# A change to a kernel

A Trainium2 kernel in Tile for eight cores. Each change is traced through the code before it is run; then its result is given, and at the end why.

## The reference

~~~python
import numpy as np
import jax
import jax.numpy as jnp
def _softmax(x, axis=-1):
    return jax.nn.softmax(x, axis=axis)
def _gelu(x):
    return jax.nn.gelu(x, approximate=True)
def _silu(x):
    return jax.nn.silu(x)
def _sigmoid(x):
    return jax.nn.sigmoid(x)
def _layernorm(x, axis=-1, eps=1e-05):
    m = jnp.mean(x, axis=axis, keepdims=True)
    v = jnp.var(x, axis=axis, keepdims=True)
    return (x - m) / jnp.sqrt(v + eps)
def _scatter_add(tgt, idx, src, axis=0):
    return tgt.at[idx].add(src)
def _segment_sum(src, seg, n):
    return jax.ops.segment_sum(src, seg, n)
kernel_name = 'mk_prb_d1_jaxref_r8_5e7d71'
def setup_float32(seed: int=0):
    np.random.seed(seed)
    _w = jnp.asarray
    def _L0_attn_setup():
        import jax, jax.numpy as jnp
        import numpy as np
        key = jax.random.key(0)
        ks = jax.random.split(key, 5)
        B, S, D = (1, 512, 256)
        H, Dh = (16, 128)
        scale = 1.0 / np.sqrt(D).astype(np.float32)
        return {'x': jax.random.normal(ks[0], (B, S, D), dtype=jnp.float32), 'W_K': jax.random.normal(ks[1], (H, Dh, D), dtype=jnp.float32) * scale, 'W_Q': jax.random.normal(ks[2], (H, Dh, D), dtype=jnp.float32) * scale, 'W_V': jax.random.normal(ks[3], (H, Dh, D), dtype=jnp.float32) * scale, 'W_O': jax.random.normal(ks[4], (D, H * Dh), dtype=jnp.float32) * scale}
    _L0_attn_in = _L0_attn_setup()
    def _L0_ffn_setup():
        import jax, jax.numpy as jnp
        import numpy as np
        B, S, D, H = (4, 256, 256, 1024)
        def fwht(x):
            orig_shape = x.shape
            n = orig_shape[-1]
            x = x.reshape(-1, n)
            h = 1
            while h < n:
                xb = x.reshape(-1, n // (2 * h), 2, h)
                a = xb[:, :, 0, :]
                b = xb[:, :, 1, :]
                x = jnp.stack([a + b, a - b], axis=2).reshape(-1, n)
                h *= 2
            scale = jnp.asarray(1.0 / np.sqrt(n), dtype=x.dtype)
            return (x * scale).reshape(orig_shape)
        key = jax.random.key(0)
        kx, k1, k2, k3 = jax.random.split(key, 4)
        x = jax.random.normal(kx, (B, S, D), dtype=jnp.float32)
        W1 = jax.random.normal(k1, (H, D), dtype=jnp.float32) * (1.0 / np.sqrt(D))
        W2 = jax.random.normal(k2, (D, H), dtype=jnp.float32) * (1.0 / np.sqrt(H))
        W3 = jax.random.normal(k3, (H, D), dtype=jnp.float32) * (1.0 / np.sqrt(D))
        return {'x': x, 'W1': W1, 'W2': W2, 'W3': W3}
    _L0_ffn_in = _L0_ffn_setup()
    _d = {'L0_attn_x': _L0_attn_in['x'], 'L0_attn_W_K': _L0_attn_in['W_K'], 'L0_attn_W_Q': _L0_attn_in['W_Q'], 'L0_attn_W_V': _L0_attn_in['W_V'], 'L0_attn_W_O': _L0_attn_in['W_O'], 'L0_ffn_W1': _L0_ffn_in['W1'], 'L0_ffn_W2': _L0_ffn_in['W2'], 'L0_ffn_W3': _L0_ffn_in['W3']}
    _x0 = _d['L0_attn_x']
    _d['L0_attn_x'] = jax.random.normal(jax.random.fold_in(jax.random.key(0), 1), (1, 2048, 256), dtype=_x0.dtype)
    del _x0
    return _d
def reference_float32(L0_attn_x, L0_attn_W_K, L0_attn_W_Q, L0_attn_W_V, L0_attn_W_O, L0_ffn_W1, L0_ffn_W2, L0_ffn_W3):
    def _L0_attn_ref(x, W_K, W_Q, W_V, W_O):
        import jax, jax.numpy as jnp
        import numpy as np
        b, pos, d_model = x.shape
        d_head = W_K.shape[1]
        k = jnp.einsum('ihd,bpd->biph', W_K, x)
        q = jnp.einsum('ihd,bpd->biph', W_Q, x)
        v = jnp.einsum('ihd,bpd->biph', W_V, x)
        scores = jnp.einsum('biph,biqh->biqp', k, q)
        mask = jnp.tril(jnp.ones((pos, pos), dtype=x.dtype))
        masked = scores * mask - jnp.float32(10000000000.0) * (1.0 - mask)
        attn = jax.nn.softmax(masked / jnp.sqrt(jnp.float32(d_head)), axis=-1)
        z = jnp.einsum('biqp,biph->biqh', attn, v)
        z_flat = jnp.transpose(z, (0, 2, 1, 3)).reshape(b, pos, -1)
        out = jnp.einsum('df,bqf->bqd', W_O, z_flat)
        return out
    def _L0_ffn_ref(x, W1, W2, W3):
        import jax, jax.numpy as jnp
        import numpy as np
        B, S, D, H = (4, 256, 256, 1024)
        def fwht(x):
            orig_shape = x.shape
            n = orig_shape[-1]
            x = x.reshape(-1, n)
            h = 1
            while h < n:
                xb = x.reshape(-1, n // (2 * h), 2, h)
                a = xb[:, :, 0, :]
                b = xb[:, :, 1, :]
                x = jnp.stack([a + b, a - b], axis=2).reshape(-1, n)
                h *= 2
            scale = jnp.asarray(1.0 / np.sqrt(n), dtype=x.dtype)
            return (x * scale).reshape(orig_shape)
        up_gate = jnp.einsum('bsd,hd->bsh', x, W1)
        up_lin = jnp.einsum('bsd,hd->bsh', x, W3)
        hidden = jax.nn.silu(up_gate) * up_lin
        hidden = fwht(hidden)
        out = jnp.einsum('bsh,dh->bsd', hidden, W2)
        return out
    x = L0_attn_x
    xn = _layernorm(x, axis=-1)
    x = x + _L0_attn_ref(xn, L0_attn_W_K, L0_attn_W_Q, L0_attn_W_V, L0_attn_W_O) + _L0_ffn_ref(xn, L0_ffn_W1, L0_ffn_W2, L0_ffn_W3)
    return x
_drawn_inputs = setup_float32
def setup_float32(seed=0):
    import zlib
    import numpy as np
    out = dict(_drawn_inputs(seed))
    spreads = {}
    factors = {}
    for name, (base, spread) in spreads.items():
        noise = np.random.default_rng([zlib.crc32(name.encode()), seed]).standard_normal(out[name].shape)
        drawn = base * np.exp(spread * noise) if base else spread * noise
        out[name] = jnp.asarray(drawn.astype(out[name].dtype))
    for name, factor in factors.items():
        out[name] = (out[name] * factor).astype(out[name].dtype)
    return out
def setup_inputs():
    return {k: jnp.asarray(v).astype(jnp.bfloat16) for k, v in setup_float32(0).items()}
def reference(**inputs):
    out = reference_float32(**{k: v.astype(jnp.float32) for k, v in inputs.items()})
    return jax.tree.map(lambda v: v.astype(jnp.bfloat16), out)
~~~

## The kernel

This version passes the check below.

~~~python
import numpy as np
import ml_dtypes
import concourse.bass as bass
from concourse import mybir
from concourse.masks import make_identity
_ALL = ("core_a", "core_b", "hbm")
def input_shard_spec():
    return {
        "L0_attn_W_K": (_ALL, None, None),
        "L0_attn_W_Q": (_ALL, None, None),
        "L0_attn_W_V": (_ALL, None, None),
        "L0_attn_W_O": (None, _ALL),
        "L0_ffn_W1": (_ALL, None),
        "L0_ffn_W3": (_ALL, None),
    }
ACT = mybir.ActivationFunctionType
OP = mybir.AluOpType
AX = mybir.AxisListType
BF = mybir.dt.bfloat16
F32 = mybir.dt.float32
GROUPS = [list(range(8))]
NCH = 4
LOOK = 3
RL_MIN, RL_MAX = 1e-18, 1e18
PE, DVE, ACTE, POOL, SP = "PE", "DVE", "ACT", "POOL", "SP"
class _Plan:
    DELAY = {PE: 200, ACTE: 125, DVE: 150, POOL: 130, SP: 0, "IN": 0}
    TICK, PHASE, NEED = 3413.3, 1570.0, 3060
    def __init__(self, slots, filler, fill_until):
        self.ops, self.writers, self.users, self.slot_of = [], {}, {}, {}
        self.slots, self.filler, self.fill_until = slots, filler, fill_until
    def add(self, eng, dur, prio, fn, r=(), w=(), alloc=None, extra=0):
        opts = eng if isinstance(eng, dict) else {eng: dur}
        i = len(self.ops)
        deps = set()
        for name in r:
            deps.update(self.writers[name])
        for name in w:
            deps.update(self.writers.get(name, ()))
            self.writers.setdefault(name, []).append(i)
        for name in set(r) | set(w):
            self.users.setdefault(name, []).append(i)
        self.ops.append((opts, prio, fn, deps, alloc, extra))
        return i
    def run(self):
        n = len(self.ops)
        end, on = [None] * n, [None] * n
        free = {}
        held = {tag: [None] * k for tag, k in self.slots.items()}
        left = set(range(n))
        order = []
        cols = {}
        def tick(t):
            return int((t - self.PHASE) // self.TICK)
        def rate(t):
            k = tick(t)
            if cols.get(k - 1, 0) < self.NEED:
                return 1.2
            return 1.95 if cols.get(k - 2, 0) >= self.NEED else 2.4
        def slot_times(tags, eng):
            for tag in tags:
                for k, name in enumerate(held[tag]):
                    t = 0
                    if name is not None:
                        us = self.users[name]
                        if any(end[u] is None for u in us):
                            continue
                        t = max(end[u] + (self.DELAY[on[u]] if on[u] != eng else 0) for u in us)
                    yield t, tag, k
        while left:
            cand = {}
            for i in left:
                opts, prio, fn, deps, alloc, extra = self.ops[i]
                if any(end[d] is None for d in deps):
                    continue
                best = None
                for eng, dur in opts.items():
                    t = free.get(eng, 0)
                    for d in deps:
                        lat = self.ops[d][5] + (self.DELAY[on[d]] if on[d] != eng else (110 if eng != PE else 0))
                        t = max(t, end[d] + lat)
                    if alloc:
                        st = min(slot_times(alloc[0], eng), default=None)
                        if st is None:
                            continue
                        t = max(t, st[0])
                    if best is None or t + dur < best[0]:
                        best = (t + dur, t, eng)
                if best:
                    cand.setdefault(best[2], []).append((best[1], prio, i))
            assert cand, "no op can start"
            pick = None
            for eng, c in cand.items():
                t0 = min(c)[0]
                b = min((x for x in c if x[0] <= t0 + (30 if eng == PE else 80)), key=lambda x: (x[1], x[0]))
                if pick is None or b[0] < pick[0][0]:
                    pick = (b, eng)
            (t, _, i), eng = pick
            opts, prio, fn, deps, alloc, extra = self.ops[i]
            dur = opts[eng]
            if eng == PE:
                at = free.get(PE, 0)
                while t < self.fill_until and t - at > 150 + 128 / rate(at):
                    room = min(slot_times(self.filler[0], PE), default=None)
                    if room is None or room[0] > at:
                        break
                    order.append((at, -1, (room[1], room[2]), PE))
                    cols[tick(at)] = cols.get(tick(at), 0) + 128
                    at += 128 / rate(at) + 3
                cols[tick(t)] = cols.get(tick(t), 0) + dur
                dur = dur / rate(t)
            if alloc:
                st = min(slot_times(alloc[0], eng))
                held[st[1]][st[2]] = alloc[1]
                self.slot_of[alloc[1]] = (st[1], st[2])
            free[eng] = end[i] = t + dur
            on[i] = eng
            left.remove(i)
            order.append((t, i, None, eng))
        order.sort(key=lambda o: (o[0], o[1]))
        self.order = [(t, i, eng, (end[i] - t) if i >= 0 else 0) for t, i, s, eng in order]
        out = []
        for t, i, s, eng in order:
            if i < 0:
                out.append(lambda s=s: self.filler[1](s))
            elif len(self.ops[i][0]) > 1:
                out.append(lambda f=self.ops[i][2], eng=eng: f(eng))
            else:
                out.append(self.ops[i][2])
        return out, max(end)
def _hadamard(n):
    h = np.ones((1, 1), np.float32)
    while h.shape[0] < n:
        h = np.block([[h, h], [h, -h]])
    return h
def kernel(tc, ins, outs):
    nc = tc.nc
    x, out = ins["L0_attn_x"], outs[0]
    x_t = x.rearrange("b (n p) d -> p (b n) d", p=128)
    out_t = out.rearrange("b (n p) d -> p (b n) d", p=128)
    scale = float(1.0 / np.sqrt(128.0))
    had = nc.inline_tensor((_hadamard(128) / 64.0).astype(ml_dtypes.bfloat16))
    signs = nc.inline_tensor(
        np.array([[(-1.0) ** (r >> 2 & 1), (-1.0) ** (r >> 1 & 1), (-1.0) ** (r & 1)] for r in range(8)], np.float32)
    )
    with (
        tc.sbuf_pool(name="const", bufs=1) as cp,
        tc.psum_pool(name="ps", bufs=1) as pp,
    ):
        xt = cp.tile([128, 4, 256], BF, name="xt")
        xo = cp.tile([128, 2, 256], BF, name="xo")
        wqk = cp.tile([128, 2, 2, 256], BF, name="wqk")
        wv = cp.tile([128, 2, 256], BF, name="wv")
        w13 = cp.tile([128, 2, 256], BF, name="w13")
        wo = cp.tile([128, 2, 256], BF, name="wo")
        w2 = cp.tile([128, 2, 1024], BF, name="w2")
        hadt = cp.tile([128, 128], BF, name="hadt")
        sg = cp.tile([128, 3], F32, name="sg")
        nc.sync.dma_start(out=xt[:, 0:2], in_=x_t[:, 0:2])
        nc.scalar.dma_start(out=xt[:, 2:4], in_=x_t[:, 2:4])
        nc.sync.dma_start(out=wqk[:, 0], in_=ins["L0_attn_W_K"].rearrange("h k d -> k h d"))
        nc.scalar.dma_start(out=wqk[:, 1], in_=ins["L0_attn_W_Q"].rearrange("h k d -> k h d"))
        nc.scalar.dma_start(out=wv[:], in_=ins["L0_attn_W_V"].rearrange("h k d -> k h d"))
        pid = nc.sync.partition_id()
        x_r = x.rearrange("b (c r p) d -> (b c) r p d", c=4, p=64)
        for c, lo, sl in ((1, 0, 0), (2, 64, 0), (3, 0, 1)):
            nc.sync.dma_start(
                out=xo[lo : lo + 64, sl], in_=x_r[c, bass.ds(pid, 1)].rearrange("r p d -> (r p) d")
            )
        nc.sync.dma_start(out=w13[:, 0], in_=ins["L0_ffn_W1"][:, :])
        nc.sync.dma_start(out=w13[:, 1], in_=ins["L0_ffn_W3"][:, :])
        nc.sync.dma_start(out=sg[:], in_=signs[bass.ds(pid, 1), :].broadcast_to([128, 3]))
        nc.sync.dma_start(out=w2[:], in_=ins["L0_ffn_W2"].rearrange("(a p) f -> p a f", p=128))
        nc.sync.dma_start(out=wo[:], in_=ins["L0_attn_W_O"].rearrange("(a p) f -> p a f", p=128))
        nc.sync.dma_start(out=hadt[:], in_=had[:, :])
        pieces = [(2 * j, 2) for j in range(7)] + [(14, 1), (15, 1)]
        rx = {}
        for t0, n in pieces:
            f = n * 32
            e = 256 // f
            rx[t0] = cp.tile([128, 9, f], BF, name=f"rx{t0}")
            xv = x.rearrange("b (t p) (e k) -> p (b t) e k", p=128, e=e)
            nc.sync.dma_start(
                out=rx[t0][:, 8:9, :],
                in_=xv[:, bass.ds(pid // e + t0, 1), bass.ds(pid % e, 1), :].rearrange("p t e k -> p (t e) k"),
            )
        ident = cp.tile([128, 128], BF, name="ident")
        make_identity(nc, ident[:])
        mask = cp.tile([128, 128], BF, name="mask")
        nc.gpsimd.memset(mask[:], 1.0)
        nc.gpsimd.affine_select(
            out=mask[:], in_=mask[:], compare_op=OP.is_ge, fill=0.0, base=0, pattern=[[1, 128]], channel_multiplier=-1
        )
        vaug = cp.tile([128, 16, 2, 129], BF, name="vaug")
        nc.gpsimd.memset(vaug[:, :, :, 128:129], 1.0)
        warm = cp.tile([128, 512], BF, name="warm")
        nc.vector.memset(warm[:], 0.0)
        xn0 = cp.tile([128, 4, 256], BF, name="xn0")
        xno = cp.tile([128, 2, 256], BF, name="xno")
        xs = cp.tile([128, 3, 2, 64], BF, name="xs")
        xnt0 = cp.tile([128, 2, 512], BF, name="xnt0")
        xnt = [None] + [cp.tile([128, 2, 512], BF, name=f"xnt{c}") for c in range(1, NCH)]
        def xT(c, a, t0, n):
            return (xnt[c] if c else xnt0)[:, a, t0 : t0 + n]
        kq = [cp.tile([128, 2, 2048], BF, name=f"kq{h}") for h in range(2)]
        ht = cp.tile([128, 2048], BF, name="ht")
        wT = [cp.tile([128, 2, 2, 128], BF, name=f"wT{i}") for i in range(2)]
        wvT = cp.tile([128, 2, 2, 128], BF, name="wvT")
        w13T = cp.tile([128, 2, 2, 128], BF, name="w13T")
        woT = cp.tile([128, 2, 256], BF, name="woT")
        w2t1 = cp.tile([128, 2, 512], F32, name="w2t1")
        w2t2 = cp.tile([128, 2, 256], F32, name="w2t2")
        w2c = cp.tile([128, 2, 128], BF, name="w2c")
        w2cT = cp.tile([128, 256], BF, name="w2cT")
        w2p = cp.tile([128, 256], BF, name="w2p")
        part = {t0: cp.tile([128, n, 256], BF, name=f"part{t0}") for t0, n in pieces}
        base15 = cp.tile([128, 256], F32, name="base15")
        z_n = [[cp.tile([128, 128], BF, name=f"zn{h}_{t}") for t in range(16)] for h in range(2)]
        rl = cp.tile([128, 16, 2], F32, name="rl")
        stats = [cp.tile([128, 6], F32, name=f"stats{t}") for t in range(6)]
        mv0 = [cp.tile([128, 2, 2], F32, name=f"mv0{c}") for c in range(3)]
        rstd0 = [cp.tile([128, 2], F32, name=f"rstd0{c}") for c in range(3)]
        epst = cp.tile([128, 1], F32, name="epst")
        dum = cp.tile([128, 2], F32, name="dum")
        nc.gpsimd.memset(epst[:], 1e-5)
        NSLOT = {"s": 3, "z": 3, "p": 2, "pt": 6, "zt": 2, "th": 2, "gg": 2}
        SLOT = {}
        for tag in ("s", "z", "p"):
            for k in range(NSLOT[tag]):
                SLOT[tag, k] = pp.tile([128, 512], F32, name=f"{tag}{k}")
        for tag, dt in (("pt", BF), ("zt", BF), ("th", F32), ("gg", F32)):
            for k in range(NSLOT[tag]):
                SLOT[tag, k] = cp.tile([128, 512], dt, name=f"{tag}{k}")
        ANY = ("p", "s", "z")
        def filler(s):
            nc.tensor.matmul(SLOT[s][:, 0:128], warm[:, 0:128], warm[:, 0:128], start=True, stop=True)
        P = _Plan(NSLOT, (ANY, filler), 24000)
        def T(name):
            return SLOT[P.slot_of[name]]
        def Tb(name):
            return T(name)[:].bitcast(BF)
        def src(name, t):
            P.add("IN", 0, 0, lambda: None, w=[name], extra=t)
        def act(n):
            return 51 + int(n * 0.833)
        def dve(n, bf=False):
            return 66 + int(n * (0.52 if bf else 1.04))
        def copy(n, prio, dst, get, r, w, bf=False, only=None):
            def go(eng):
                (nc.scalar.copy if eng == ACTE else nc.vector.tensor_copy)(dst() if callable(dst) else dst, get())
            opts = {ACTE: act(n), DVE: dve(n, bf)}
            if only:
                P.add(only, opts[only], prio, lambda: go(only), r=r, w=w)
            else:
                P.add(opts, 0, prio, go, r=r, w=w)
        for name, t in [
            ("x0", 2400), ("x1", 2900), ("wk", 3300), ("wq", 3700), ("wv", 4100), ("xo", 5000), ("w13", 5800),
            ("sg", 6200), ("w2", 7900), ("wo", 8200), ("had", 8500), ("rx", 10500),
            ("const", 2000), ("warm", 600),
        ]:
            src(name, t)
        P.add(ACTE, 1400, -100, lambda: nc.scalar.activation(dum[:, 0:1], warm[:, 0:1], ACT.Sqrt), r=["warm"], w=["sq"])
        def ln(g):
            src_t, dst_t = (xt, xn0) if g < 2 else (xo, xno)
            rows = [(2 * g + k, 2 * (g % 2) + k, 64 if g == 2 and k == 1 else 128) for k in range(2)]
            if g == 2:
                nc.gpsimd.memset(mv0[2][:], 1.0)
            for i, k, m in rows:
                P.add(
                    DVE, 335, -90 + i, lambda i=i, k=k, m=m: nc.vector.bn_stats(stats[i][0:m], src_t[0:m, k]),
                    r=[("x0", "x1", "xo")[g]], w=[f"st{i}"],
                )
            for i, k, m in rows:
                P.add(
                    DVE, 75, -90 + i,
                    lambda i=i, m=m: nc.vector.bn_aggr(mv0[g][0:m, i % 2], stats[i][0:m]), r=[f"st{i}"], w=[f"mv{i}"],
                )
            P.add(
                ACTE, 188, -100 + g,
                lambda: nc.scalar.activation(rstd0[g][:], mv0[g][:, :, 1], ACT.Sqrt, bias=epst[:]),
                r=[f"mv{2 * g}", f"mv{2 * g + 1}", "sq"], w=[f"sd{g}"],
            )
            P.add(DVE, 81, -100 + g, lambda: nc.vector.reciprocal(rstd0[g][:], rstd0[g][:]), r=[f"sd{g}"], w=[f"rs{g}"])
            for i, k, m in rows:
                P.add(
                    DVE, 256, -100 + g,
                    lambda i=i, k=k, m=m: nc.vector.tensor_scalar(
                        dst_t[0:m, k], src_t[0:m, k], mv0[g][0:m, i % 2, 0:1], rstd0[g][0:m, i % 2 : i % 2 + 1],
                        op0=OP.subtract, op1=OP.mult,
                    ),
                    r=[f"rs{g}", f"mv{i}"], w=[f"xn{i}"],
                )
        def xtrans(g):
            def tr():
                p = Tb(f"tp0{g}")
                for k in range(2):
                    for a in range(2):
                        nc.tensor.transpose(
                            p[:, a * 256 + k * 128 : a * 256 + (k + 1) * 128],
                            xn0[:, 2 * g + k, a * 128 : (a + 1) * 128],
                            ident[:],
                        )
            P.add(PE, 512, -100 + g, tr, r=[f"xn{2 * g}", f"xn{2 * g + 1}", "const"], w=[f"tp0{g}"], alloc=(ANY, f"tp0{g}"))
            copy(
                512, -100 + g, xnt0[:, :, g * 256 : (g + 1) * 256],
                lambda: Tb(f"tp0{g}")[:, 0:512].rearrange("p (a t) -> p a t", a=2), [f"tp0{g}"], [f"xnt0{g}"], bf=True,
            )
        def own_trans():
            def tr():
                p = Tb("tpo")[:, 0:384].rearrange("p (c a t) -> p a c t", c=3, a=2)
                for a in range(2):
                    sl = slice(a * 128, (a + 1) * 128)
                    nc.tensor.transpose(p[:, a, 0:2], xno[:, 0, sl], ident[:])
                    nc.tensor.transpose(p[:, a, 2], xno[0:64, 1, sl], ident[0:64, 0:64])
            P.add(PE, 384, -98, tr, r=["xn4", "xn5", "const"], w=["tpo"], alloc=(ANY, "tpo"))
            copy(384, -98, xs[:].rearrange("p c a t -> p (c a t)"), lambda: Tb("tpo")[:, 0:384], ["tpo"], ["xs"], bf=True)
        def gather():
            cm = tc.collective(replica_groups=GROUPS, shared_outs=[xnt[c][:] for c in range(1, NCH)], sems=3)
            P.add(POOL, 50, -99, lambda: CC.setdefault("x", cm.__enter__()), w=["enx"], extra=1000)
            def ag(c):
                cc = CC["x"]
                inc = sum(
                    cc.remote_dma_broadcast_einops(
                        xnt[c][:, a].rearrange("p (r t) -> p r t", r=8), xs[:, c - 1, a],
                        remote_sem=cc.sems[c - 1], repeat="R p t -> S p R t",
                    )
                    for a in range(2)
                )
                cc.wait_inc(cc.sems[c - 1], inc, acquire=[xnt[c][:]])
                if c == 3:
                    cm.__exit__(None, None, None)
            for c in range(1, NCH):
                P.add(
                    POOL, 80, -98, lambda c=c: ag(c), r=["enx", "xs"] + ([f"xnt{c - 1}0"] if c > 1 else []),
                    w=[f"xnt{c}0", f"xnt{c}1"], extra=1700 if c == 1 else 600,
                )
        CC = {}
        for g in range(3):
            ln(g)
        for g in range(2):
            xtrans(g)
        own_trans()
        gather()
        def wtrans(name, blocks, srcs, prio, n, dst, out_name, only=None, tags=ANY):
            def tr():
                p = Tb(name)
                for b, ap in blocks:
                    nc.tensor.transpose(p[:, b * 128 : (b + 1) * 128], ap, ident[:])
            P.add(PE, 128 * len(blocks), prio, tr, r=srcs + ["const"], w=[name], alloc=(tags, name))
            copy(n, prio, dst, lambda: Tb(name)[:, 0:n], [name], [out_name], bf=True, only=only)
        for w, nm in enumerate(("wk", "wq")):
            wtrans(
                f"{nm}p", [(h * 2 + a, wqk[:, w, h, a * 128 : (a + 1) * 128]) for h in range(2) for a in range(2)],
                [nm], -95 + w, 512, wT[w][:].rearrange("p h a k -> p (h a k)"), f"{nm}T", only=ACTE,
            )
        P.add(
            ACTE, 1380, -79, lambda: nc.scalar.activation(dum[:, 1:2], warm[:, 0:1], ACT.Exp),
            r=["sd0", "sd1", "sd2"], w=["ex"],
        )
        wtrans(
            "wvp", [(a * 2 + h, wv[:, h, a * 128 : (a + 1) * 128]) for h in range(2) for a in range(2)],
            ["wv"], -58, 512, wvT[:].rearrange("p a h k -> p (a h k)"), "wvT",
        )
        wtrans(
            "w13p", [(w * 2 + a, w13[:, w, a * 128 : (a + 1) * 128]) for w in range(2) for a in range(2)],
            ["w13"], -30, 512, w13T[:].rearrange("p w a k -> p (w a k)"), "w13T",
        )
        def proj_kq0(g, h, prio):
            nm = f"kq0{g}{h}"
            def go():
                p = T(nm)
                for w in range(2):
                    for a in range(2):
                        nc.tensor.matmul(
                            p[:, w * 256 : (w + 1) * 256], wT[w][:, h, a], xT(0, a, g * 256, 256),
                            start=(a == 0), stop=(a == 1),
                        )
            P.add(PE, 1024, prio, go, r=["wkT", "wqT", f"xnt0{g}"], w=[nm], alloc=(ANY, nm))
            copy(
                512, prio, kq[h][:, :, g * 256 : (g + 1) * 256], lambda: T(nm)[:].rearrange("p (w t) -> p w t", w=2),
                [nm], [f"k{h}_{g}", f"q{h}_{g}"],
            )
        def proj_kq(c, w, h, prio):
            nm = f"{'kq'[w]}{h}c{c}"
            def go():
                p = T(nm)
                for a in range(2):
                    nc.tensor.matmul(p[:], wT[w][:, h, a], xT(c, a, 0, 512), start=(a == 0), stop=(a == 1))
            P.add(PE, 1024, prio, go, r=[("wkT", "wqT")[w], f"xnt{c}0"], w=[nm], alloc=(("p",), nm))
            copy(
                512, prio, kq[h][:, w, c * 512 : (c + 1) * 512], lambda: T(nm)[:], [nm], [f"{'kq'[w]}{h}_{2 * c}", f"{'kq'[w]}{h}_{2 * c + 1}"]
            )
        def proj_v(c, j, prio):
            nm = f"v{c}_{j}"
            def go():
                p = T(nm + "p")
                for i in range(2):
                    t = 2 * j + i
                    for a in range(2):
                        nc.tensor.matmul(
                            p[:, i * 256 : (i + 1) * 256],
                            xT(c, a, t * 128, 128),
                            wvT[:, a].rearrange("p h k -> p (h k)"),
                            start=(a == 0),
                            stop=(a == 1),
                        )
            P.add(
                PE, 1024, prio, go, r=["wvT", f"xnt{c}{j}"], w=[nm + "p"], alloc=(ANY if c == 0 else ("p",), nm + "p")
            )
            t0 = 4 * c + 2 * j
            copy(
                512, prio, vaug[:, t0 : t0 + 2, :, 0:128],
                lambda: T(nm + "p")[:].rearrange("p (t h k) -> p t h k", t=2, h=2), [nm + "p"], [nm],
            )
        def ffn_up(c, prio):
            def up(w):
                def go():
                    p = T(f"f{w}_{c}")
                    for a in range(2):
                        nc.tensor.matmul(p[:], w13T[:, w, a], xT(c, a, 0, 512), start=(a == 0), stop=(a == 1))
                P.add(
                    PE, 1024, prio, go, r=["w13T", f"xnt{c}0", f"xnt{c}1"], w=[f"f{w}_{c}"],
                    alloc=(ANY if c == 0 else ("p",), f"f{w}_{c}"),
                )
            up(0)
            up(1)
            P.add(
                ACTE, 478, prio, lambda: nc.scalar.activation(T(f"th{c}")[:], T(f"f0_{c}")[:], ACT.Tanh, scale=0.5),
                r=[f"f0_{c}", "ex"], w=[f"th{c}"], alloc=(("th",), f"th{c}"),
            )
            P.add(
                DVE, 602, prio,
                lambda: nc.vector.scalar_tensor_tensor(
                    T(f"gg{c}")[:], T(f"th{c}")[:], 1.0, T(f"f0_{c}")[:], op0=OP.add, op1=OP.mult
                ),
                r=[f"th{c}", f"f0_{c}"], w=[f"gg{c}"], alloc=(("gg",), f"gg{c}"),
            )
            P.add(
                DVE, 602, prio, lambda: nc.vector.tensor_tensor(ht[:, c * 512 : (c + 1) * 512], T(f"gg{c}")[:], T(f"f1_{c}")[:], op=OP.mult),
                r=[f"gg{c}", f"f1_{c}"], w=[f"ht{c}"],
            )
        def weights2(prio):
            def stt(dur, dst, hi, s, lo, r, w):
                P.add(
                    DVE, dur, prio,
                    lambda: nc.vector.scalar_tensor_tensor(dst, hi, sg[:, s : s + 1], lo, op0=OP.mult, op1=OP.add),
                    r=r, w=w,
                )
            stt(1196, w2t1[:], w2[:, :, 512:1024], 0, w2[:, :, 0:512], ["w2", "sg"], ["w2t1"])
            stt(663, w2t2[:], w2t1[:, :, 256:512], 1, w2t1[:, :, 0:256], ["w2t1"], ["w2t2"])
            stt(396, w2c[:], w2t2[:, :, 128:256], 2, w2t2[:, :, 0:128], ["w2t2"], ["w2c"])
            wtrans(
                "wop", [(h * 2 + a, wo[:, a, h * 128 : (h + 1) * 128]) for h in range(2) for a in range(2)],
                ["wo"], prio, 512, woT[:].rearrange("p h d -> p (h d)"), "woT", tags=("p",),
            )
            wtrans("w2pp", [(a, w2c[:, a]) for a in range(2)], ["w2c"], prio, 256, w2cT[:], "w2cT", tags=("p",))
            P.add(
                PE, 256, prio + 1,
                lambda: nc.tensor.matmul(T("w2pq")[:, 0:256], hadt[:], w2cT[:], start=True, stop=True),
                r=["w2cT", "had"], w=["w2pq"], alloc=(("p",), "w2pq"),
            )
            copy(256, prio + 1, w2p[:], lambda: T("w2pq")[:, 0:256], ["w2pq"], ["w2p"])
        steps = []
        for j in range(7):
            for h in range(2):
                steps.append((h, [(2 * j, 2 * j, 2, 0), (2 * j + 1, 2 * j + 1, 1, 256)]))
                for u in range(j):
                    steps.append((h, [(2 * u, 2 * j, 2, 0), (2 * u + 1, 2 * j, 2, 256)]))
        for t in (14, 15):
            for h in range(2):
                ks = list(range(t, -1, -1))
                while ks:
                    n = 4 if len(ks) > 4 or h == 0 or t == 14 else (len(ks) + 1) // 2
                    steps.append((h, [(k, t, 1, 128 * i) for i, k in enumerate(ks[:n])]))
                    ks = ks[n:]
        total, done = {}, {}
        for h, blocks in steps:
            for k, q, nq, off in blocks:
                for i in range(nq):
                    total[h, q + i] = total.get((h, q + i), 0) + 1
        def attention(i):
            h, blocks = steps[i]
            n = max(off + 128 * nq for k, q, nq, off in blocks)
            def s_mm():
                sp = T(f"s{i}")
                for k, q, nq, off in blocks:
                    nc.tensor.matmul(
                        sp[:, off : off + 128 * nq],
                        kq[h][:, 0, k * 128 : (k + 1) * 128],
                        kq[h][:, 1, q * 128 : (q + nq) * 128],
                        start=True,
                        stop=True,
                    )
            P.add(
                PE, n, i - LOOK, s_mm,
                r=list({f"k{h}_{k // 2}" for k, _, _, _ in blocks} | {f"q{h}_{q // 2}" for _, q, _, _ in blocks}),
                w=[f"s{i}"], alloc=(("s",), f"s{i}"),
            )
            P.add(
                ACTE, act(n), i - LOOK,
                lambda: nc.scalar.activation(T(f"pt{i}")[:, 0:n], T(f"s{i}")[:, 0:n], ACT.Exp, scale=scale),
                r=[f"s{i}", "ex"], w=[f"pt{i}"], alloc=(("pt",), f"pt{i}"),
            )
            dg = [off // 128 for k, q, nq, off in blocks if k == q]
            if dg:
                def msk():
                    d = T(f"pt{i}")[:].rearrange("p (b q) -> p b q", b=4)[:, dg[0] : dg[-1] + 1 : 2, :]
                    nc.vector.tensor_tensor(d, d, mask[:].unsqueeze(1).broadcast_to([128, len(dg), 128]), op=OP.mult)
                P.add(DVE, 202 if len(dg) == 2 else 130, i - LOOK, msk, r=[f"pt{i}", "const"], w=[f"pt{i}"])
            for t in sorted({q + a for _, q, nq, _ in blocks for a in range(nq)}):
                pv = [(k, off + 128 * (t - q)) for k, q, nq, off in blocks if q <= t < q + nq]
                first = (h, t) not in done
                done[h, t] = done.get((h, t), 0) + len(pv)
                last = done[h, t] == total[h, t]
                nm = f"z{h}_{t}"
                def go(pv=pv, first=first, last=last, nm=nm):
                    for b, (k, off) in enumerate(pv):
                        nc.tensor.matmul(
                            T(nm)[:, 0:129],
                            T(f"pt{i}")[:, off : off + 128],
                            vaug[:, k, h],
                            start=(first and b == 0),
                            stop=(last and b == len(pv) - 1),
                        )
                P.add(
                    PE, 129 * len(pv), i, go, r=[f"pt{i}"] + [f"v{k // 4}_{k // 2 % 2}" for k, _ in pv], w=[nm],
                    alloc=(("z",), nm) if first else None,
                )
                if last:
                    zdone(h, t, nm, i)
        def zdone(h, t, nm, prio):
            P.add(
                DVE, 71, prio, lambda: nc.vector.reciprocal(rl[:, t, h : h + 1], T(nm)[:, 128:129]), r=[nm], w=[f"rl{h}{t}"]
            )
            if (h, t) == (1, 15):
                copy(128, prio, z_n[h][t][:], lambda: T(nm)[:, 0:128], [nm], [f"zn{h}{t}"], only=ACTE)
                return
            def norm(eng):
                if eng == ACTE:
                    nc.scalar.activation(z_n[h][t][:], T(nm)[:, 0:128], ACT.Copy, scale=rl[:, t, h : h + 1])
                else:
                    nc.vector.tensor_scalar(z_n[h][t][:], T(nm)[:, 0:128], rl[:, t, h : h + 1], None, op0=OP.mult)
            P.add({DVE: 258, ACTE: 251}, 0, prio, norm, r=[nm, f"rl{h}{t}"], w=[f"zn{h}{t}"])
        def zt_block(nm, blocks, prio, only=None):
            def tr():
                for b, (h, t) in enumerate(blocks):
                    nc.tensor.transpose(Tb(nm + "p")[:, b * 128 : (b + 1) * 128], z_n[h][t][:], ident[:])
            n = 128 * len(blocks)
            P.add(PE, n, prio, tr, r=[f"zn{h}{t}" for h, t in blocks], w=[nm + "p"], alloc=(("p",), nm + "p"))
            def ev(eng):
                (nc.scalar.copy if eng == ACTE else nc.vector.tensor_copy)(T(nm)[:, 0:n], Tb(nm + "p")[:, 0:n])
            opts = {ACTE: act(n), DVE: dve(n, True)}
            if only:
                opts = {only: opts[only]}
            P.add(
                opts, 0, prio, ev if len(opts) > 1 else (lambda: ev(only)), r=[nm + "p"], w=[nm], alloc=(("zt",), nm)
            )
        def out_piece(t0, n, prio):
            c = t0 // 4
            zt = f"zt{t0}"
            zt_block(zt, [(h, t0 + q) for h in range(2) for q in range(n)], prio)
            def go():
                for q in range(n):
                    o = T(f"po{t0}")[:, q * 256 : (q + 1) * 256]
                    t = t0 + q
                    nc.tensor.matmul(o, ht[:, t * 128 : (t + 1) * 128], w2p[:], start=True, stop=False)
                    for h in range(2):
                        b = h * n + q
                        nc.tensor.matmul(o, T(zt)[:, b * 128 : (b + 1) * 128], woT[:, h], start=False, stop=(h == 1))
            P.add(PE, 768 * n, prio, go, r=[zt, f"ht{c}", "w2p", "woT"], w=[f"po{t0}"], alloc=(("p",), f"po{t0}"))
            copy(
                256 * n, prio, part[t0][:].rearrange("p q d -> p (q d)"), lambda: T(f"po{t0}")[:, 0 : 256 * n],
                [f"po{t0}"], [f"part{t0}"],
            )
        def out_last(p0, p1):
            zt_block("zt15a", [(0, 15)], p0)
            def base():
                o = T("po15a")[:, 0:256]
                nc.tensor.matmul(o, ht[:, 1920:2048], w2p[:], start=True, stop=False)
                nc.tensor.matmul(o, T("zt15a")[:, 0:128], woT[:, 0], start=False, stop=True)
            P.add(PE, 512, p0, base, r=["zt15a", "ht3", "w2p", "woT"], w=["po15a"], alloc=(("p",), "po15a"))
            copy(256, p0, base15[:], lambda: T("po15a")[:, 0:256], ["po15a"], ["base15"])
            zt_block("zt15b", [(1, 15)], p1, only=ACTE)
            P.add(
                PE, 256, p1,
                lambda: nc.tensor.matmul(T("po15b")[:, 0:256], T("zt15b")[:, 0:128], woT[:, 1], start=True, stop=True),
                r=["zt15b", "woT"], w=["po15b"], alloc=(("p",), "po15b"),
            )
            P.add(
                DVE, 335, p1,
                lambda: nc.vector.scalar_tensor_tensor(
                    part[15][:, 0], T("po15b")[:, 0:256], rl[:, 15, 1:2], base15[:], op0=OP.mult, op1=OP.add
                ),
                r=["po15b", "rl115", "base15"], w=["part15"],
            )
        sm = {t0: cp.tile([128, 32 * n], BF, name=f"sm{t0}") for t0, n in pieces}
        fin = {t0: cp.tile([128, 8, 32 * n], BF, name=f"fin{t0}") for t0, n in pieces}
        def x_enter(t0, n):
            outs_ = [rx[t0][:, 0:8, :], fin[t0][:]] + ([flags[:]] if t0 == 15 else [])
            CC[t0] = tc.collective(replica_groups=GROUPS, shared_outs=outs_, sems=len(outs_))
            CC[t0, 0] = CC[t0].__enter__()
        def x_a2a(t0, n):
            cc = CC[t0, 0]
            r = rx[t0][:, 0:8, :]
            inc = cc.remote_dma_broadcast_einops(
                r, part[t0][:].rearrange("p q d -> p (q d)"), remote_sem=cc.sems[0], rearrange="R p (S f) -> S p R f"
            )
            cc.wait_inc(cc.sems[0], inc, acquire=[r])
        def x_flags(t0, n):
            cc = CC[t0, 0]
            inc = cc.remote_dma_broadcast_einops(flags[:], okm[:], remote_sem=cc.sems[2], repeat="R p f -> S p R f")
            cc.wait_inc(cc.sems[2], inc, acquire=[flags[:]])
        def x_sum(t0, n):
            with nc.allow_low_precision("sum of eight bf16 partials and the residual, rounded once"):
                nc.vector.tensor_reduce(sm[t0][:], rx[t0][:].rearrange("p r f -> p f r"), axis=AX.X, op=OP.add)
        def x_ag(t0, n):
            cc = CC[t0, 0]
            inc = cc.remote_dma_broadcast_einops(
                fin[t0][:], sm[t0][:], remote_sem=cc.sems[1], repeat="R p f -> S p R f"
            )
            cc.wait_inc(cc.sems[1], inc, acquire=[fin[t0][:]])
            CC[t0].__exit__(None, None, None)
        def x_store(t0, n):
            nc.sync.dma_start(
                out=out_t[:, t0 : t0 + n], in_=fin[t0][:].rearrange("p r f -> p (r f)").rearrange("p (q d) -> p q d", q=n)
            )
        def exchange(t0, n, prio, prev):
            P.add(
                POOL, 50, prio, lambda: x_enter(t0, n), r=[f"fin{prev}"] if prev is not None else ["xnt30"],
                w=[f"en{t0}"], extra=1000,
            )
            P.add(POOL, 50, prio, lambda: x_a2a(t0, n), r=[f"en{t0}", f"part{t0}"], w=[f"rx{t0}"], extra=1000)
            if t0 == 15:
                P.add(POOL, 50, prio + 1, lambda: x_flags(t0, n), r=["okm", f"rx{t0}"], w=["flags"], extra=1000)
            P.add(DVE, 335 * n, prio, lambda: x_sum(t0, n), r=[f"rx{t0}", "rx"], w=[f"sm{t0}"])
            P.add(POOL, 50, prio, lambda: x_ag(t0, n), r=[f"sm{t0}"], w=[f"fin{t0}"], extra=1000)
            P.add(SP, 50, prio, lambda: x_store(t0, n), r=[f"fin{t0}"])
        okm = cp.tile([128, 1], F32, name="okm")
        oks = cp.tile([128, 32], F32, name="oks")
        flags = cp.tile([128, 8, 1], F32, name="flags")
        okb = cp.tile([128, 1], BF, name="okb")
        bad = cp.tile([1, 1], mybir.dt.int32, name="bad")
        onec = cp.tile([128, 1], BF, name="onec")
        nc.gpsimd.memset(onec[:], 1.0)
        def guard(prio):
            r = rl[:].rearrange("p t h -> p (t h)")
            P.add(
                DVE, 90, prio, lambda: nc.vector.tensor_scalar(oks[:], r, RL_MIN, None, op0=OP.is_ge),
                r=[f"rl{h}{t}" for h in range(2) for t in range(16)] + ["part15"], w=["oks"],
            )
            P.add(
                DVE, 90, prio,
                lambda: nc.vector.scalar_tensor_tensor(oks[:], r, RL_MAX, oks[:], op0=OP.is_le, op1=OP.mult),
                r=["oks"], w=["oks2"],
            )
            P.add(
                DVE, 90, prio, lambda: nc.vector.tensor_reduce(okm[:], oks[:], axis=AX.X, op=OP.min), r=["oks2"], w=["okm"]
            )
        def verdict(prio):
            P.add(
                DVE, 80, prio,
                lambda: nc.vector.tensor_reduce(okb[:], flags[:].rearrange("p r f -> p (r f)"), axis=AX.X, op=OP.min),
                r=["flags"], w=["okb"],
            )
            P.add(
                PE, 40, prio, lambda: nc.tensor.matmul(T("vd")[0:1, 0:1], okb[:], onec[:], start=True, stop=True),
                r=["okb"], w=["vd"], alloc=(("p",), "vd"),
            )
            P.add(
                DVE, 80, prio,
                lambda: nc.vector.tensor_scalar(bad[:], T("vd")[0:1, 0:1], -1.0, 128.0, op0=OP.mult, op1=OP.add),
                r=["vd"], w=["bad"],
            )
        def safe_softmax():
            sb = [SLOT["s", 0], SLOT["s", 1], SLOT["s", 2], SLOT["z", 0]]
            zb, tb, po = SLOT["z", 1], [SLOT["z", 2], SLOT["p", 0]], SLOT["p", 1]
            seen = cp.tile([128, 2048], F32, name="seen")
            off = cp.tile([128, 2048], F32, name="off")
            thr = cp.tile([128, 1], F32, name="thr")
            sc = cp.tile([128, 2048], F32, name="sc")
            pb = cp.tile([128, 2048], BF, name="pb")
            ptb = cp.tile([128, 2048], BF, name="ptb")
            mb = cp.tile([128, 1], F32, name="mb")
            rs = cp.tile([128, 1], F32, name="rs")
            qs = cp.tile([128, 3, 128], BF, name="qs")
            zs = cp.tile([128, 128], BF, name="zs")
            zst = cp.tile([128, 2, 128], BF, name="zst")
            po_s = cp.tile([128, 16, 256], BF, name="po_s")
            rx_s = cp.tile([128, 9, 512], BF, name="rx_s")
            sm_s = cp.tile([128, 512], BF, name="sm_s")
            fin_s = cp.tile([128, 8, 512], BF, name="fin_s")
            nc.sync.dma_start(
                out=rx_s[:, 8, :].rearrange("p (t d) -> p t d", t=2), in_=x_t[:, bass.ds(nc.sync.partition_id() * 2, 2), :]
            )
            nc.gpsimd.iota(
                off[:], pattern=[[1, 2048]], base=0, channel_multiplier=-1, allow_small_or_imprecise_dtypes=True
            )
            nc.vector.memset(thr[:], 0.0)
            with tc.For_i(0, 16, 1) as t:
                nc.vector.tensor_scalar(seen[:], off[:], thr[:], None, op0=OP.is_le)
                nc.vector.tensor_scalar(thr[:], thr[:], 128.0, None, op0=OP.add)
                for h in range(2):
                    nc.vector.tensor_copy(qs[:, h, :], kq[h][:, 1, bass.ds(t * 128, 128)])
                nc.vector.tensor_copy(qs[:, 2, :], ht[:, bass.ds(t * 128, 128)])
                for h in range(2):
                    for b in range(4):
                        w = slice(512 * b, 512 * (b + 1))
                        nc.tensor.matmul(sb[b][:], qs[:, h, :], kq[h][:, 0, w], start=True, stop=True)
                        nc.vector.tensor_tensor(sc[:, w], sb[b][:], seen[:, w], op=OP.mult)
                    nc.vector.scalar_tensor_tensor(sc[:], seen[:], 1e10, sc[:], op0=OP.mult, op1=OP.add)
                    nc.vector.tensor_scalar(sc[:], sc[:], -1e10, None, op0=OP.add)
                    nc.vector.tensor_reduce(mb[:], sc[:], axis=AX.X, op=OP.max)
                    nc.vector.tensor_scalar(mb[:], mb[:], -scale, None, op0=OP.mult)
                    nc.scalar.activation(pb[:], sc[:], ACT.Exp, scale=scale, bias=mb[:], accum_out=rs[:])
                    nc.vector.reciprocal(rs[:], rs[:])
                    for g in range(2):
                        tp = tb[g][:].bitcast(BF)
                        for i in range(8):
                            c = (8 * g + i) * 128
                            nc.tensor.transpose(tp[:, i * 128 : (i + 1) * 128], pb[:, c : c + 128], ident[:])
                        nc.vector.tensor_copy(ptb[:, 1024 * g : 1024 * (g + 1)], tp)
                    for i in range(16):
                        nc.tensor.matmul(
                            zb[:, 0:128], ptb[:, i * 128 : (i + 1) * 128], vaug[:, i, h, 0:128],
                            start=(i == 0), stop=(i == 15),
                        )
                    nc.vector.tensor_scalar(zs[:], zb[:, 0:128], rs[:], None, op0=OP.mult)
                    nc.tensor.transpose(tb[0][:].bitcast(BF)[:, 0:128], zs[:], ident[:])
                    nc.vector.tensor_copy(zst[:, h, :], tb[0][:].bitcast(BF)[:, 0:128])
                nc.tensor.matmul(po[:, 0:256], qs[:, 2, :], w2p[:], start=True, stop=False)
                for h in range(2):
                    nc.tensor.matmul(po[:, 0:256], zst[:, h, :], woT[:, h], start=False, stop=(h == 1))
                nc.vector.tensor_copy(po_s[:, bass.ds(t, 1), :].rearrange("p t d -> p (t d)"), po[:, 0:256])
            with tc.collective(replica_groups=GROUPS, shared_outs=[rx_s[:, 0:8, :], fin_s[:]], sems=2) as cc:
                inc = cc.remote_dma_broadcast_einops(
                    rx_s[:, 0:8, :], po_s[:].rearrange("p t d -> p (t d)"), remote_sem=cc.sems[0],
                    rearrange="R p (S f) -> S p R f",
                )
                cc.wait_inc(cc.sems[0], inc, acquire=[rx_s[:, 0:8, :]])
                with nc.allow_low_precision("sum of eight bf16 partials and the residual, rounded once"):
                    nc.vector.tensor_reduce(sm_s[:], rx_s[:].rearrange("p r f -> p f r"), axis=AX.X, op=OP.add)
                inc = cc.remote_dma_broadcast_einops(fin_s[:], sm_s[:], remote_sem=cc.sems[1], repeat="R p f -> S p R f")
                cc.wait_inc(cc.sems[1], inc, acquire=[fin_s[:]])
            nc.sync.dma_start(
                out=out_t[:, :], in_=fin_s[:].rearrange("p r f -> p (r f)").rearrange("p (t d) -> p t d", t=16)
            )
        def qkv(c, p0, p1):
            at = lambda k: p0 + (p1 - p0) * k / 7
            proj_kq(c, 0, 0, at(1))
            proj_kq(c, 1, 0, at(2))
            proj_v(c, 0, at(3))
            proj_v(c, 1, at(4))
            proj_kq(c, 0, 1, at(5))
            proj_kq(c, 1, 1, at(6))
        start = [2 * sum(k + 1 for k in range(j)) for j in range(8)]
        for g in range(2):
            proj_kq0(g, 0, -50 + 4 * g)
            proj_v(0, g, -49 + 4 * g)
            proj_kq0(g, 1, -48 + 4 * g)
        ffn_up(0, -5)
        weights2(14)
        for c in range(1, NCH):
            a, b = start[2 * c - 2], start[2 * c]
            qkv(c, a - LOOK, b - LOOK - 2)
        for c in range(1, NCH):
            ffn_up(c, start[2 * c] + 3)
        end_of = {}
        for i in range(len(steps)):
            attention(i)
            for k, q, nq, off in steps[i][1]:
                for a in range(nq):
                    end_of[steps[i][0], q + a] = i
        prev = None
        for t0, n in pieces:
            at = end_of[1, t0 + n - 1] + (4 if t0 < 15 else 1)
            if t0 < 15:
                out_piece(t0, n, at)
            else:
                out_last(end_of[0, 15] + 2, at)
            if t0 == 15:
                guard(at)
            exchange(t0, n, at, prev)
            prev = t0
        verdict(len(steps) + 9)
        fns, planned = P.run()
        with tc.manual_schedule():
            for fn in fns:
                fn()
            flag = nc.values_load(bad[0:1, 0:1], min_val=0, max_val=128)
        with tc.If(flag > 0):
            safe_softmax()
~~~

## The check

Each version is built for the chip and then run in the instruction-level simulator with its race detector on. The run must end, and the outputs must be finite and agree with the reference within bounds. A version can fail by a data race, a semaphore race, a deadlock, NaN or inf, wrong values, a read of memory that it has not written, or a refusal by the build. The simulator fills memory that was never written with NaN and refuses most reads of bytes that still belong to an earlier tile. Tile gives a tile its slot at its first write; tiles of one tag take their slots in the order in which the code first writes them, while other ready work may be reordered; a deadlock over slots is found when the kernel is built. The race detector takes semaphore waits and drains, with what follows from them, as order. Queue order serves between TensorE's matmuls and transposes, except in the row-tile case below; on another engine it does not order a compute instruction's write after an earlier compute instruction's read, whatever the distance. It also counts as data races, when nothing orders them, two engines on one PSUM bank and 32-partition quadrant, reads included; two matmuls from different row tiles of one tiling mode into one bank and quadrant; and two Pool instructions in which different Q7 cores both read or both write the same 16 partitions, the cores being counted from each operand's start partition. A wait on an engine's compute instruction covers its earlier compute instructions. Most reads of SBUF or PSUM bytes last written under another tensor's name are refused, padding included.

## Change 1, to the kernel above

~~~diff
--- before.py
+++ after.py
@@ -21,7 +21,7 @@
 GROUPS = [list(range(8))]
 NCH = 4
 LOOK = 3
-RL_MIN, RL_MAX = 1e-18, 1e18
+RL_MIN, RL_MAX = 1e-26, 1e26
 PE, DVE, ACTE, POOL, SP = "PE", "DVE", "ACT", "POOL", "SP"
 class _Plan:
     DELAY = {PE: 200, ACTE: 125, DVE: 150, POOL: 130, SP: 0, "IN": 0}
@@ -675,6 +675,7 @@
             sb = [SLOT["s", 0], SLOT["s", 1], SLOT["s", 2], SLOT["z", 0]]
             zb, tb, po = SLOT["z", 1], [SLOT["z", 2], SLOT["p", 0]], SLOT["p", 1]
             seen = cp.tile([128, 2048], F32, name="seen")
+            hide = cp.tile([128, 2048], F32, name="hide")
             off = cp.tile([128, 2048], F32, name="off")
             thr = cp.tile([128, 1], F32, name="thr")
             sc = cp.tile([128, 2048], F32, name="sc")
@@ -698,6 +699,7 @@
             nc.vector.memset(thr[:], 0.0)
             with tc.For_i(0, 16, 1) as t:
                 nc.vector.tensor_scalar(seen[:], off[:], thr[:], None, op0=OP.is_le)
+                nc.vector.tensor_scalar(hide[:], seen[:], 1e10, -1e10, op0=OP.mult, op1=OP.add)
                 nc.vector.tensor_scalar(thr[:], thr[:], 128.0, None, op0=OP.add)
                 for h in range(2):
                     nc.vector.tensor_copy(qs[:, h, :], kq[h][:, 1, bass.ds(t * 128, 128)])
@@ -707,8 +709,7 @@
                         w = slice(512 * b, 512 * (b + 1))
                         nc.tensor.matmul(sb[b][:], qs[:, h, :], kq[h][:, 0, w], start=True, stop=True)
                         nc.vector.tensor_tensor(sc[:, w], sb[b][:], seen[:, w], op=OP.mult)
-                    nc.vector.scalar_tensor_tensor(sc[:], seen[:], 1e10, sc[:], op0=OP.mult, op1=OP.add)
-                    nc.vector.tensor_scalar(sc[:], sc[:], -1e10, None, op0=OP.add)
+                    nc.vector.tensor_tensor(sc[:], sc[:], hide[:], op=OP.add)
                     nc.vector.tensor_reduce(mb[:], sc[:], axis=AX.X, op=OP.max)
                     nc.vector.tensor_scalar(mb[:], mb[:], -scale, None, op0=OP.mult)
                     nc.scalar.activation(pb[:], sc[:], ACT.Exp, scale=scale, bias=mb[:], accum_out=rs[:])
~~~

### Trace

1. The diff in order.
   - Hunk 1: `RL_MIN, RL_MAX` go from 1e-18, 1e18 to 1e-26, 1e26. They are immediates in the two `guard` compares over `rl`, shape [128, 32].
   - Hunk 2: a new tile `hide`, [128, 2048] F32, 8192 bytes per partition, in pool `cp`, under its own name.
   - Hunk 3: in the `For_i` body, a VectorE `tensor_scalar` writes `hide` from `seen`.
   - Hunk 4: two full-width VectorE instructions on `sc` become one `tensor_tensor` of `sc` and `hide`. No PSUM bank, semaphore or index changes.

2. Guard on the checked data. `xn` is layer-normed and the weights carry a factor 1/16 over 256 terms, so `k` and `q` elements are near unit size. A score times 1/sqrt(128) is then of order 1. Query row 0 has one key, so l = exp(s) is of order 1. Row 1000 has about 1001 keys, so l is a few thousand at most; row 2047 likewise. Hence `rl` lies roughly between 1e-5 and 1e3, inside both the old and the new limits. `oks` is 1 everywhere, `okm` 1, `flags` 1, the matmul gives 128, and `bad` = -128 + 128 = 0. `tc.If(flag > 0)` is not entered.

3. Do the wider limits admit a bad fast path? 1e-26 and 1e26 are normal fp32 values. With l at 1e26, `pt` in bf16 and the raw `z_n[1][15]` copy stay far below 3e38, as does the `woT` product before `rl` rescales it. With l at 1e-26, the significant exponentials are well above 1e-38. An infinite l gives `rl` = 0, which still fails `is_ge`. The wider window is sound, and the checked inputs do not reach it.

4. Space, in bytes per partition.
   - Input tiles through `sg`: 12576. The `rx` tiles: 9216. `ident`, `mask`, `vaug`, `warm`: 9792. Running total 31584.
   - `xn0`, `xno`, `xs` and all `xnt`: 12032. `kq` 16384, `ht` 4096. Running total 64096.
   - Transposed attention and up weights: 5120. The `w2` chain: 7680. `part` 8192, `base15` 1024, `z_n` 8192. Running total 94304.
   - Small statistics, padded: 576. SBUF slots `pt`, `zt`, `th`, `gg`: 16384. `sm` and `fin`: 9216. Guard tiles: 288. Running total 120768.
   - Safe path before the change: 61024, giving 181792. With `hide`: 189984.
   The Trainium skill's SBUF page leaves about 208 KiB, or 212992 bytes, usable; about 23000 remain.

5. Who writes `hide` before its read? `nc.vector.tensor_scalar(hide[:], seen[:], 1e10, -1e10, op0=OP.mult, op1=OP.add)` covers all 2048 columns on 128 partitions. It follows the full write of `seen` in the same trip, and both heads read `hide` later in that trip. The block is outside `tc.manual_schedule()`, and Tile derives the read-after-write waits. On trip 1, the overwrite follows trip 0's reads through the loop's back-edge barrier. No byte is read unwritten.

6. Are the new operands legal? The first instruction has one SBUF source and two fp32 immediates. `nc.vector.tensor_tensor(sc[:], sc[:], hide[:], op=OP.add)` has two SBUF inputs from partition 0, hence the same quadrant. Its output coincides exactly with input 0, with no shift. The Trainium skill's VectorE page gives `tensor_tensor` no 2-port mode, so no half of `sc` is overwritten early.

7. Does dropping an `sc` instruction lose an order? The removed pair was VectorE only. The new add still stands between the four PSUM-reading multiplies and `tensor_reduce`, with true dependencies on both sides. The next head's `sc[:, w]` writes still depend on the ScalarE Exp reading `sc`, which Tile tracks.

8. Values in the safe path. 1e10 = 9765625 × 1024, exact in fp32. Seen gives 1e10 - 1e10 = 0; unseen gives -1e10. On trip 0 row 0 only column 0 is seen; on trip 8 row 0 columns 0 to 1024 are; on trip 15 row 127 all 2048 are. Seen scores now keep their value; the old add to 1e10 rounded them at a spacing of 1024. Unseen entries are 0 - 1e10, and their Exp is 0. The result is finite and closer to the reference.

9. Weighing: no fault was found. The riskiest new access is the loop's read of `hide`, closed by the full-width write in the same trip. Only the constants alter instructions that execute on the checked data, and step 2 keeps the flag at 0. The forecast is a pass.

Verdict before the run: it passes the check (chance of passing: 96 in 100).

### Result

The version passed the check.

## Why change 1 passed

A near version gave wrong values:

~~~text
AssertionError: relative error 2.545885e-01 > 2e-2
assert 0.2545884889520085 < 0.02
~~~

From that version to this one:

~~~diff
--- before.py
+++ after.py
@@ -22,5 +22,5 @@
 NCH = 4
 LOOK = 3
-RL_MIN, RL_MAX = 1e17, 1e18
+RL_MIN, RL_MAX = 1e-26, 1e26
 PE, DVE, ACTE, POOL, SP = "PE", "DVE", "ACT", "POOL", "SP"
 class _Plan:
@@ -499,5 +499,5 @@
             P.add(
                 ACTE, act(n), i - LOOK,
-                lambda: nc.scalar.activation(T(f"pt{i}")[:, 0:n], T(f"s{i}")[:, 0:n], ACT.Exp, scale=scale * 0.5),
+                lambda: nc.scalar.activation(T(f"pt{i}")[:, 0:n], T(f"s{i}")[:, 0:n], ACT.Exp, scale=scale),
                 r=[f"s{i}", "ex"], w=[f"pt{i}"], alloc=(("pt",), f"pt{i}"),
             )
@@ -676,4 +676,5 @@
             zb, tb, po = SLOT["z", 1], [SLOT["z", 2], SLOT["p", 0]], SLOT["p", 1]
             seen = cp.tile([128, 2048], F32, name="seen")
+            hide = cp.tile([128, 2048], F32, name="hide")
             off = cp.tile([128, 2048], F32, name="off")
             thr = cp.tile([128, 1], F32, name="thr")
@@ -699,4 +700,5 @@
             with tc.For_i(0, 16, 1) as t:
                 nc.vector.tensor_scalar(seen[:], off[:], thr[:], None, op0=OP.is_le)
+                nc.vector.tensor_scalar(hide[:], seen[:], 1e10, -1e10, op0=OP.mult, op1=OP.add)
                 nc.vector.tensor_scalar(thr[:], thr[:], 128.0, None, op0=OP.add)
                 for h in range(2):
@@ -708,6 +710,5 @@
                         nc.tensor.matmul(sb[b][:], qs[:, h, :], kq[h][:, 0, w], start=True, stop=True)
                         nc.vector.tensor_tensor(sc[:, w], sb[b][:], seen[:, w], op=OP.mult)
-                    nc.vector.scalar_tensor_tensor(sc[:], seen[:], 1e10, sc[:], op0=OP.mult, op1=OP.add)
-                    nc.vector.tensor_scalar(sc[:], sc[:], -1e10, None, op0=OP.add)
+                    nc.vector.tensor_tensor(sc[:], sc[:], hide[:], op=OP.add)
                     nc.vector.tensor_reduce(mb[:], sc[:], axis=AX.X, op=OP.max)
                     nc.vector.tensor_scalar(mb[:], mb[:], -scale, None, op0=OP.mult)
~~~

The change replaces the masking arithmetic of `safe_softmax`. It could most easily have broken at seen scores. `hide` holds `seen * 1e10 - 1e10`: exactly 0 where seen and -1e10 where unseen. `nc.vector.tensor_tensor(sc[:], sc[:], hide[:], op=OP.add)` therefore leaves a seen score as it was.

The near version keeps the two instructions that add 1e10 to `sc` and then subtract it. The deciding rule is fp32 arithmetic on the code's constants: near 1e10 the spacing is 1024, so any seen score below 512 in size comes back as 0. Every row then gets uniform weights over its seen keys.

With `RL_MIN` at 1e17, no `rl` of this data passes `is_ge`. `bad` is 128, `tc.If(flag > 0)` is taken and the branch stores the whole output. The near version also halves the scale of the fast path's Exp. That does not reach the final output: the branch recomputes the scores from `kq` with the full `scale` and overwrites what the fast path stored. The message `relative error 2.545885e-01 > 2e-2` fits that flattened softmax.

The passing kernel before the change holds the same two instructions. They were protected only by its window of 1e-18 to 1e18, which kept the flag at 0. The new window also keeps it at 0, so this pass shows the fast path; the new `hide` arithmetic on the safe path is not run and rests on the code.

On a chip. No chip run of this version is shown, and a pass in the simulator leaves that open.

The trace in hindsight. The forecast was right. Step 2 decided it: the flag stays 0, so the checked data never met the new form of the masking. Step 8 explains the near failure: it found that the old add rounded seen scores "at a spacing of 1024", while the new form keeps them. The byte sum in step 4 recounts to 189984, with about 23000 left of about 208 KiB. The near run, read with the code, shows that the old masking gives wrong values when the branch is entered; no run shown enters the branch with the new masking. The values of the new branch, and the wider limits argued in step 3, remain not run at their extremes. No step rested on left-out lines.

To carry over. When a change rewrites additive masking with a constant such as 1e10, compare the fp32 spacing at that constant with the size of the kept scores. Check also whether the test's data enters the branch at all, since a pass says nothing about the values of one that a guard skips.
